# A change to a kernel

A Trainium2 kernel in raw Bass. Each change is traced through the code before it is run; then its result is given, and at the end why.

## The inputs

From the reference program:

~~~python
kernel_name = 'mk_gps_d2_gnn_r64_6ef481'
~~~

The reference program's inputs, by name, type and shape:

~~~text
x: float32 [128, 512]
src: int32 [2048]
dst: int32 [2048]
edge_weight: float32 [2048]
L0_gnn_W_gcn: float32 [2, 512, 512]
L0_gnn_b_gcn: float32 [2, 512]
L0_gnn_W_mlp: float32 [2, 512, 512]
L0_gnn_b_mlp: float32 [2, 512]
L0_mix_Wq: float32 [512, 512]
L0_mix_Wkv: float32 [1024, 512]
L0_ffn_Wg: float32 [512, 8]
L0_ffn_W1: float32 [8, 512, 1024]
L0_ffn_b1: float32 [8, 1024]
L0_ffn_W2: float32 [8, 1024, 512]
L0_ffn_b2: float32 [8, 512]
L1_gnn_W: float32 [512, 512]
L1_gnn_b: float32 [512]
L1_gnn_diffusion_weights: float32 [4]
L1_mix_W_qkv: float32 [512, 1536]
L1_mix_W_out: float32 [512, 512]
L1_mix_b_out: float32 [512]
L1_ffn_gate_w: float32 [512, 16]
L1_ffn_routing_bias: float32 [16]
L1_ffn_w1: float32 [16, 512, 1365]
L1_ffn_w2: float32 [16, 512, 1365]
L1_ffn_w3: float32 [16, 1365, 512]
L1_ffn_sw1: float32 [512, 1365]
L1_ffn_sw2: float32 [512, 1365]
L1_ffn_sw3: float32 [1365, 512]
~~~

## The kernel

This version passes the check below. Parts that the changes do not touch are left out, as marked.

~~~python
import numpy as np
import concourse.bass as bass
from concourse import mybir
ALU = mybir.AluOpType
ACT = mybir.ActivationFunctionType
AX_X = mybir.AxisListType.X
F32 = mybir.dt.float32
F32R = mybir.dt.float32r
I32 = mybir.dt.int32
P = 128
D = 512
KT = D // P
EDGES = 2048
ET = EDGES // P
EQ = 4
HEADS = 8
DH = D // HEADS
PAIRS = HEADS // 2
PW = 2 * (DH + 1)
E0 = 8
F0 = 1024
TOP0 = max(P * 2 // E0, 1)
EG = P // TOP0
GROUPS = E0 // EG
# ... lines 25 to 28 left out
NE = E1 + 1
CHUNK = [(0, 512), (512, 512), (1024, F1 - 1024)]
NC = len(CHUNK)
FT = -(-F1 // P)
JOIN = 3
JOINED = NE // JOIN * JOIN - (NE % JOIN == 0) * JOIN
assert NE - JOINED == 2
ALONE = JOIN
CARRY = [F1 * j // P * P for j in range(1, JOIN)]
CARRY = [0] + [F1 * j - c for j, c in zip(range(1, JOIN), CARRY)] + [0]
TILES = [(F1 + CARRY[j]) // P for j in range(JOIN - 1)] + [-(-(F1 + CARRY[JOIN - 1]) // P), FT]
LAST_ROWS = [P] * (JOIN - 1) + [F1 + CARRY[JOIN - 1] - (TILES[JOIN - 1] - 1) * P, F1 - (FT - 1) * P]
H_COLS = max(FT * P, F1 + max(CARRY))
DOWN = [[(0, 3), (3, 3), (6, 3), (9, n - 9)] for n in TILES]
HT_CHUNK = [[(0, 4), (4, 4), (8, n - 8)] for n in TILES]
W3_UNITS = len(DOWN[0])
UNITS = 2 * KT + W3_UNITS
SLOTS = 5
SMALL = (3 * ET, 2 * KT, 4, KT * E0, KT * E1, E1)
SETS = 2 * GROUPS * CHUNKS0
PAIRS_N = 6
SLOT = 3 * D
LN_EPS = 1e-5
ATT_EPS = 1e-6
LEAK = 0.01
TINY = 1e-37
HALF = [slice(0, D // 2), slice(D // 2, D)]
HALF_T = [slice(0, KT // 2), slice(KT // 2, KT)]
def even(n):
    return n + n % 2
def up32(n):
    return -(-n // 32) * 32
def gps_kernel(nc, x, small_in, gcn_w, mlp_w, mlp_b, wq0, wk0, wv0, w1_0, b1_0, w2_0, b2_0,
               gnn_w, gnn_b, wq1, wk1, wv1, wout, bout, w1, w2, sw1, sw2, w3, out):
    base = up32(nc.sbuf_base)
    size_set = KT * EG * D * 4
    at_d = base + SLOTS * size_set + 32
    size_w = KT * D * 4
    size_pair = 2 * SLOT * 4
    def slot_at(i):
        return base + size_set * i
    def place(name, shape, dt, at):
        return nc.alloc_sbuf_tensor_at(name, shape, dt, offset=at)
    class Cursor:
        def __init__(self, at):
            self.at = at
        def __call__(self, name, shape, dt=F32):
            t = place(name, shape, dt, self.at)
            self.at += up32(int(np.prod(shape[1:])) * 4)
            return t
    w_set = [place(f"w_set{i}", [P, KT, EG, D], F32, slot_at(i)) for i in range(SLOTS)]
# ... lines 80 to 108 left out
    s_hi = [place(f"s_hi{i}", [P, SLOT], F32R, at) for i, at in enumerate(pair_at)]
    s_lo = [place(f"s_lo{i}", [P, SLOT], F32R, at + SLOT * 4) for i, at in enumerate(pair_at)]
# ... lines 111 to 115 left out
    x3 = x0
    xn = d("xn", [P, D])
# ... lines 118 to 136 left out
    def part(i):
        return small_sb[:, sum(SMALL[:i]):sum(SMALL[:i + 1])]
# ... lines 139 to 159 left out
    x1_total, minus_mean3, x3_squares = sums[:, 1:2], sums[:, 6:7], sums[:, 7:8]
# ... lines 161 to 171 left out
    hT_hi = d("hT_hi", [P, FT, P], F32R)
    hT_lo = d("hT_lo", [P, FT, P], F32R)
# ... lines 174 to 202 left out
    ps = nc.alloc_psum_tensor("ps", [P, 8, 512], F32)
    def bank(i):
        return ps[:, i, :]
    def tiles(i):
        return ps[:, i, :].rearrange("p (t n) -> p t n", t=KT)
    def row_of(i):
        return ps[:, i:i + NC, :].rearrange("p b n -> p (b n)")[:, 0:F1]
    def half_tiles(i, b):
        return ps[:, i + b, HALF[0]].rearrange("p (t n) -> p t n", t=KT // 2)
    def half_bank(i):
        return ps[:, i, HALF[0]]
    x2_ps = [half_bank(4), half_bank(7)]
    unit_1_ps = [half_bank(2), half_bank(3)]
    wout_halves = [ps[:, 2, 0:1 + D // 2], half_bank(6)]
    x_halves = [ps[:, i, HALF[0]].rearrange("p (t n) -> p t n", t=KT // 2) for i in (0, 6)]
    mix_halves = [ps[:, i, HALF[0]].rearrange("p (t n) -> p t n", t=KT // 2) for i in (0, 7)]
    mean2_ps = ps[:, 5, 0:2]
    GATE = slice(even(F1), even(F1) + E1)
    gate1_out = ps[:, 2, even(F1) - 2 * D:even(F1) - 2 * D + E1]
    def both_halves(i):
        return ps[:, i:i + 2, HALF[0]].rearrange("p b (t n) -> p b t n", t=KT // 2)
    def poly_bank(k):
        return bank(6 - k % 2)[:, 3 * P:4 * P]
    def sem(name):
        return nc.alloc_semaphore(name)
    ld_x, ld_small, ld_rows = sem("ld_x"), sem("ld_small"), sem("ld_rows")
    ld_k, ld_q, ld_v, ld_gnn_w, ld_wout = sem("ld_k"), sem("ld_q"), sem("ld_v"), sem("ld_gnn_w"), sem("ld_wout")
    ld_gcn = [sem(f"ld_gcn{i}") for i in range(2)]
    ld_mlp = [sem(f"ld_mlp{i}") for i in range(2)]
    ld_b, ld_l1_rows = sem("ld_b"), sem("ld_l1_rows")
    ld_set = [[sem(f"ld_set{i}_{t}") for t in range(KT)] for i in range(SLOTS)]
    ld_up = [[sem(f"ld_w{w}_{k}") for k in range(KT)] for w in (1, 2)]
    ld_down = [sem(f"ld_w3_{u}") for u in range(W3_UNITS)]
    consts = sem("consts")
    pool_seq = sem("pool_seq")
    seq = sem("seq")
    var_ready, rstd_ready = sem("var_ready"), sem("rstd_ready")
    deg_ready, dinv_ready = sem("deg_ready"), sem("dinv_ready")
    xn_ready, xnT_ps, xnT_ready = sem("xn_ready"), sem("xnT_ps"), sem("xnT_ready")
    hot_ready, hot_used = sem("hot_ready"), sem("hot_used")
    adj1_ready, adjT_ps, adjT_ready = sem("adj1_ready"), sem("adjT_ps"), sem("adjT_ready")
    y_ps, y_ready = sem("y_ps"), sem("y_ready")
    q_ps, k_ps, v_ps = sem("q_ps"), sem("k_ps"), sem("v_ps")
    negq_ready, negk_ready, expq_ready, expk_ready = (sem(n) for n in ("negq_ready", "negk_ready", "expq_ready", "expk_ready"))
    qphi_ready, kphi_ready, v_ready = sem("qphi_ready"), sem("kphi_ready"), sem("v_ready")
    scale_ps, xsT_ready = sem("scale_ps"), sem("xsT_ready")
    kv_ps, kv_ready, att_ps, mix_ready = sem("kv_ps"), sem("kv_ready"), sem("att_ps"), sem("mix_ready")
    ah_ps, ah_ready, gcn_ps, gcn_ready = sem("ah_ps"), sem("ah_ready"), sem("gcn_ps"), sem("gcn_ready")
    mlp_ps, leak_ready, gnn_ready = sem("mlp_ps"), sem("leak_ready"), sem("gnn_ready")
    gate0_ps, max0_ready, exp0_ready, probs_ready = sem("gate0_ps"), sem("max0_ready"), sem("exp0_ready"), sem("probs_ready")
    probs_bc, rank_seq = sem("probs_bc"), sem("rank_seq")
    poly_ps, poly_ready = sem("poly_ps"), sem("poly_ready")
    tok_ready, hot_gate_ready, gather_ps, exT_ready = sem("tok_ready"), sem("hot_gate_ready"), sem("gather_ps"), sem("exT_ready")
    gateT_ps, scatter_ready = sem("gateT_ps"), sem("scatter_ready")
    mid_ready, midT_ps, midT_ready = sem("mid_ready"), sem("midT_ps"), sem("midT_ready")
    ffn_used, unit_ps, unit_ready, ffn0_ps, x2_ready = (sem(n) for n in ("ffn_used", "unit_ps", "unit_ready", "ffn0_ps", "x2_ready"))
    mean2_ps_ready, poly_sums_ps, poly_sums_ready = sem("mean2_ps_ready"), sem("poly_sums_ps"), sem("poly_sums_ready")
    ld_gnn_b, scaled_poly_ready, zT_ps, zT_ready = sem("ld_gnn_b"), sem("scaled_poly_ready"), sem("zT_ps"), sem("zT_ready")
    x1_ready, x1_total_ready, squares_ready, gate_parts = (sem(n) for n in ("x1_ready", "x1_total_ready", "squares_ready", "gate_parts"))
    wout_sum_ready = sem("wout_sum_ready")
    gnn1_ps, mixT_ps, mixT_ready, wout_ps = sem("gnn1_ps"), sem("mixT_ps"), sem("mixT_ready"), sem("wout_ps")
    x_hi_ready, x_lo_ready = sem("x_hi_ready"), sem("x_lo_ready")
    negmax1_ready, exp1_ready, weights_ready = sem("negmax1_ready"), sem("exp1_ready"), sem("weights_ready")
    hi_ready, lo_ready, used, pads = sem("hi_ready"), sem("lo_ready"), sem("used"), sem("pads")
    act_ready, h_ready, carry_ready = sem("act_ready"), sem("h_ready"), sem("carry_ready")
    hT_ps, hT_hi_ready, hT_lo_ready = sem("hT_ps"), sem("hT_hi_ready"), sem("hT_lo_ready")
    out_ready, out_stored = sem("out_ready"), sem("out_stored")
    N_CONSTS = 7
    RANK_STEPS = 4
    def row(v):
        return v.rearrange("(a n) -> a n", a=1)
    def set_no(g, r, w):
        return 2 * CHUNKS0 * g + CHUNKS0 * w + r
    def loads_of(n):
        return 16 * (n // SLOTS + 1)
    def used_of(n, t):
        return KT * n + t + 1
    def kind_of(e):
        return e % JOIN if e < JOINED else ALONE
    def unit_w1(e, k):
        return k if isinstance(e, int) and e == 0 else UNITS * e - KT + k
    def unit_w2(e, k):
        if isinstance(e, int) and e == 0:
            return unit_w1(0, KT + k)
        if isinstance(e, int) and e == NE - 1:
            return unit_w1(e, KT + 1 + k)
        return UNITS * e - KT + 2 * KT + k
    def unit_w3(e, u):
        if isinstance(e, int) and e == NE - 2:
            return unit_w1(NE - 1, KT if u == 0 else 2 * KT + u)
        if isinstance(e, int) and e == NE - 1:
            return unit_w1(e, 3 * KT + u)
        return UNITS * e + UNITS + u
    def pair_of_w1(e, k):
        return (k if isinstance(e, int) and e == 0 else k - KT) % PAIRS_N
    def pair_of_w2(e, k):
        if isinstance(e, int) and e in (0, NE - 1):
            return pair_of_w1(e, unit_w2(e, k) - unit_w1(e, 0))
        return (k + KT) % PAIRS_N
    def pair_of_w3(e, u):
        if isinstance(e, int) and e >= NE - 2:
            return pair_of_w1(NE - 1, unit_w3(e, u) - unit_w1(NE - 1, 0))
        return u % PAIRS_N
    block = nc.Block()
    with block as blk:
        @blk.sync
        def _(sp):
            sp.dma_start(x0[:], x).then_inc(ld_x, 16)
            sp.dma_start(wk0_sb[:], wk0).then_inc(ld_k, 16)
            sp.dma_start(wq0_sb[:], wq0).then_inc(ld_q, 16)
            sp.dma_start(gcn0_sb[:], gcn_w[0]).then_inc(ld_gcn[0], 16)
            sp.dma_start(wv0_sb[:], wv0).then_inc(ld_v, 16)
            sp.dma_start(mlp0_sb[:], mlp_w[0]).then_inc(ld_mlp[0], 16)
            sp.dma_start(gcn1_sb[:], gcn_w[1]).then_inc(ld_gcn[1], 16)
            sp.dma_start(mlp1_sb[:], mlp_w[1]).then_inc(ld_mlp[1], 16)
            def load_set(g, r, w, t):
                slot = set_no(g, r, w) % SLOTS
                source = (w1_0, w2_0)[w]
                sp.dma_start(w_set[slot][:, t], source[g, r, :, t]).then_inc(ld_set[slot][t], 16)
            for r in range(CHUNKS0):
                for t in range(KT):
                    load_set(0, r, 0, t)
                if r == 0:
                    sp.wait_ge(hot_used, ET // EQ)
            for t in range(KT):
                load_set(0, 0, 1, t)
            sp.wait_ge(k_ps, 1)
            load_set(0, 1, 1, 0)
            sp.wait_ge(q_ps, 1)
            load_set(0, 1, 1, 1)
            sp.wait_ge(y_ps, 1)
            load_set(0, 1, 1, 2)
            sp.wait_ge(v_ps, 1)
            load_set(0, 1, 1, 3)
            sp.wait_ge(mlp_ps, 1)
            load_set(1, 0, 0, 0)
            sp.wait_ge(gcn_ps, 2)
# ... lines 340 to 343 left out
            for g, r, w in ((1, 1, 0), (1, 0, 1), (1, 1, 1)):
                for t in range(KT):
                    sp.wait_ge(ffn_used, used_of(set_no(g, r, w) - SLOTS, t))
                    load_set(g, r, w, t)
            for t, (to, w, landed) in enumerate(((wk1_sb, wk1, ld_k), (wq1_sb, wq1, ld_q), (wv1_sb, wv1, ld_v),
                                                 (gnn_w_sb, gnn_w, ld_gnn_w))):
                sp.wait_ge(ffn_used, used_of(set_no(0, 1, 1), t))
                sp.dma_start(to[:], w).then_inc(landed, 16)
            sp.wait_ge(ffn_used, used_of(set_no(1, 0, 0), 1))
            sp.dma_start(wout_sb[:, :, 2:2 + D], wout).then_inc(ld_wout, 16)
            def load_up(raw, landed, w, k):
                sp.dma_start(raw[k][:], w[P * k:P * k + P, :]).then_inc(landed[k], 16)
            def load_down(e, u, kind):
                t0, n = DOWN[kind][u]
                w = w3[bass.ds(e, 1)].rearrange("a p t n -> (a p) t n")
                sp.dma_start(w3_raw[u][:, 0:n], w[:, t0:t0 + n]).then_inc(ld_down[u], 16)
            def one(w, i):
                return w[bass.ds(i, 1)].rearrange("a r n -> (a r) n")
            def next_w1(e):
                for k in range(KT):
                    sp.wait_ge(lo_ready, unit_w1(e - 1, k) + 1)
                    load_up(w1_raw, ld_up[0], one(w1, e - 1), k)
            def next_w2(e):
                for k in range(KT):
                    sp.wait_ge(lo_ready, unit_w2(e - 1, k) + 1)
                    load_up(w2_raw, ld_up[1], one(w2, e - 1), k)
            def next_w3(e, kind):
                for u in range(W3_UNITS):
                    sp.wait_ge(lo_ready, unit_w3(e - 1, u) + 1)
                    load_down(e, u, kind)
            sp.wait_ge(unit_ps, 2)
            sp.dma_start(bout_all[:], row(bout).to_broadcast([P, D])).then_inc(ld_l1_rows, 16)
            for k in range(KT):
                load_up(w1_raw, ld_up[0], sw1, k)
            for k in range(KT):
                load_up(w2_raw, ld_up[1], sw2, k)
            for u in range(W3_UNITS):
                load_down(0, u, kind_of(0))
            next_w1(1)
            next_w2(1)
            next_w1(2)
            next_w3(1, kind_of(1))
            next_w2(2)
            with sp.Fori(JOIN, JOINED, JOIN) as e0:
                for j in range(JOIN):
                    e = e0 + j
                    next_w1(e)
                    next_w3(e - 1, (j - 1) % JOIN)
                    next_w2(e)
            for e in range(JOINED, NE - 1):
                next_w1(e)
                next_w3(e - 1, kind_of(e - 1))
                next_w2(e)
            next_w1(NE - 1)
            next_w3(NE - 2, kind_of(NE - 2))
            next_w2(NE - 1)
            next_w3(NE - 1, kind_of(NE - 1))
            sp.wait_ge(out_ready, 1)
            sp.dma_start(out, xn[:]).then_inc(out_stored, 16)
            sp.wait_ge(out_stored, 16)
        @blk.gpsimd
        def _(pool):
            pg = nc.gpsimd
            n = [0]
            def then(ins):
                n[0] += 1
                ins.then_inc(pool_seq, 1)
                pool.wait_ge(pool_seq, n[0])
            pg.iota(iota[:], [[1, P]], base=0, channel_multiplier=0, allow_small_or_imprecise_dtypes=True).then_inc(consts, 1)
            pg.memset(neg_half[:], -0.5).then_inc(consts, 1)
            then(pg.memset(ident[:], 0.0))
            pg.affine_select(out=ident[:], in_=ident[:], compare_op=ALU.not_equal, fill=1.0, base=0,
                             pattern=[[-1, P]], channel_multiplier=1).then_inc(consts, 1)
            pg.memset(ones[:], 1.0).then_inc(consts, 1)
            then(pg.memset(below[:], 1.0))
            pg.affine_select(out=below[:], in_=below[:], compare_op=ALU.is_gt, fill=0.0, base=0,
                             pattern=[[-1, P]], channel_multiplier=1).then_inc(consts, 1)
            then(pg.memset(below16[:], 1.0))
            pg.affine_select(out=below16[:], in_=below16[:], compare_op=ALU.is_gt, fill=0.0, base=0,
                             pattern=[[1, E1], [-1, E1]], channel_multiplier=0).then_inc(consts, 1)
            then(pg.memset(group_rows[:], 0.0))
            v = group_rows[:].rearrange("p g (j t) -> p (g j) t", j=EG)
            pg.affine_select(out=v, in_=v, compare_op=ALU.not_equal, fill=1.0, base=0,
                             pattern=[[-1, E0], [0, TOP0]], channel_multiplier=1).then_inc(consts, 1)
            def rsqrt_var(l):
                pool.wait_ge(var_ready, l + 1)
                pg.tensor_tensor(rstd[:], var_eps[:], neg_half[:], ALU.pow).then_inc(rstd_ready, 1)
            pool.wait_ge(consts, 2)
            rsqrt_var(0)
            pool.wait_ge(deg_ready, 1)
            pg.tensor_tensor(deg[:, 1:2], deg[:, 0:1], neg_half[:], ALU.pow).then_inc(dinv_ready, 1)
            rsqrt_var(1)
            rsqrt_var(2)
            def clear_pads(pairs):
                for i in pairs:
                    pg.memset(s_hi[i][:, F1:even(F1)].bitcast(F32), 0.0).then_inc(pads, 1)
                    pg.memset(s_lo[i][:, F1:even(F1)].bitcast(F32), 0.0).then_inc(pads, 1)
            pool.wait_ge(ffn0_ps, 2)
            clear_pads(range(4))
            pool.wait_ge(ld_small, 16)
            for k in range(KT):
                hi, lo = s_hi[pair_of_w1(0, k)][:, GATE], s_lo[pair_of_w1(0, k)][:, GATE]
                pg.tensor_copy(hi, gate1_w[:, k]).then_inc(gate_parts, 1)
                pool.wait_ge(gate_parts, 2 * k + 1)
                pg.tensor_tensor(lo, gate1_w[:, k], hi.bitcast(F32), ALU.subtract).then_inc(gate_parts, 1)
            pool.wait_ge(q_ps, 2)
            clear_pads(range(4, 5))
            pool.wait_ge(gnn1_ps, 1)
            clear_pads(range(5, PAIRS_N))
            rsqrt_var(3)
        @blk.scalar
        def _(act):
# ... lines 456 to 461 left out
            def copy_xnT(l, i):
                act.wait_ge(xnT_ps, l + 1)
                a.copy(xnT[:], tiles(i)).then_inc(xnT_ready, 1)
            def exp_q(l):
                act.wait_ge(negq_ready, l + 1)
                a.activation(neg_q[:], neg_q[:], ACT.Exp).then_inc(expq_ready, 1)
            def exp_k(l):
                act.wait_ge(negk_ready, l + 1)
                a.activation(neg_k[:], neg_k[:], ACT.Exp).then_inc(expk_ready, 1)
            def copy_v(l):
                act.wait_ge(v_ps, l + 1)
                v_in = bank(4).rearrange("p (h v) -> p h v", h=HEADS)
                if l == 0:
                    a.copy(v_aug[:, :, 0:DH], v_in).then_inc(v_ready, 1)
                else:
                    act.wait_ge(rstd_ready, 3)
                    a.activation(v_aug[:, :, 0:DH], v_in, ACT.Copy, scale=rstd[:]).then_inc(v_ready, 1)
            def copy_ah(i):
                act.wait_ge(ah_ps, i + 1)
                a.copy(ahT[:], tiles(1)).then_inc(ah_ready, 1)
            def leaked(layer):
                act.wait_ge(mlp_ps, layer + 1)
                a.mul(leak[:], bank(0), LEAK).then_inc(leak_ready, 1)
# ... lines 485 to 499 left out
            for g in range(GROUPS):
                for r in range(CHUNKS0):
                    act.wait_ge(ffn_used, used_of(set_no(g, r, 0), KT - 1))
                    if CHUNKS0 * g + r > 0:
                        act.wait_ge(midT_ps, CHUNKS0 * g + r)
                    a.activation(mid[:], bank(3 + CHUNKS0 * g + r), ACT.Gelu).then_inc(mid_ready, 1)
                if g == 0:
                    act.wait_ge(ffn_used, used_of(set_no(g, 1, 1), KT - 1))
                    a.activation(unit_out[:], bank(2), ACT.Copy, accum_out=unit_sum[:, 0:1]).then_inc(unit_ready, 1)
            for b in range(2):
                act.wait_ge(unit_ps, b + 1)
                a.activation(unit_out[:, HALF[b]], unit_1_ps[b], ACT.Copy,
                             accum_out=unit_sum[:, 1 + b:2 + b]).then_inc(unit_ready, 1)
# ... lines 513 to 516 left out
            for b in range(2):
                a.copy(x2[:, HALF[b]], x2_ps[b]).then_inc(x2_ready, 1)
            def hi_up(g, pair, raw, landed, e):
                act.wait_ge(landed, 16 * (e + 1))
                if not (isinstance(g, int) and g < PAIRS_N):
                    act.wait_ge(used, g - PAIRS_N + 1)
                a.copy(s_hi[pair][:, 0:F1], raw[:]).then_inc(hi_ready, 1)
            def hi_w1(e, k):
                hi_up(unit_w1(e, k), pair_of_w1(e, k), w1_raw[k], ld_up[0][k], e)
            def hi_w2(e, k):
                hi_up(unit_w2(e, k), pair_of_w2(e, k), w2_raw[k], ld_up[1][k], e)
            def hi_w3(e, u, kind):
                n = DOWN[kind][u][1]
                act.wait_ge(ld_down[u], 16 * (e + 1))
                act.wait_ge(used, unit_w3(e, u) - PAIRS_N + 1)
                a.copy(s_hi[pair_of_w3(e, u)][:, 0:n * D], w3_raw[u][:, 0:n].rearrange("p t n -> p (t n)")).then_inc(hi_ready, 1)
            def silu(e):
                act.wait_ge(used, unit_w1(e, KT - 1) + 1)
                if not (isinstance(e, int) and e == 0):
                    act.wait_ge(h_ready, e)
                else:
                    act.wait_ge(rstd_ready, 4)
                a.activation(act_a[:], row_of(0), ACT.Silu, scale=rstd[:]).then_inc(act_ready, 1)
            def hT_to_hi(e, c, kind):
                act.wait_ge(hT_ps, NC * e + c + 1)
                t0, n = HT_CHUNK[kind][c]
                a.copy(hT_hi[:, t0:t0 + n], tiles(NC + c)[:, 0:n]).then_inc(hT_hi_ready, 1)
            exp_k(1)
            copy_v(1)
# ... lines 546 to 548 left out
            for k in range(KT):
                if k > 1:
                    act.wait_ge(wout_sum_ready, k - 1)
                a.activation((xn, gnn)[k % 2][:], wout_sb[:, k, 2:2 + D], ACT.Copy, accum_out=wout_sum[:, k]).then_inc(wout_sum_ready, 1)
            hi_w1(0, 0)
            exp_q(1)
# ... lines 555 to 560 left out
            act.wait_ge(wout_sum_ready, KT)
            a.activation(xn[:], x1[:], ACT.Copy, accum_out=x1_total).then_inc(x1_total_ready, 1)
            hi_w1(0, 3)
            for b in range(2):
# ... lines 565 to 567 left out
            act.wait_ge(x1_total_ready, 1)
            a.activation(xn[:], x3[:], ACT.Square, scale=D ** -0.5, accum_out=x3_squares).then_inc(squares_ready, 1)
            act.wait_ge(q_ps, 2)
            act.wait_ge(k_ps, 2)
# ... lines 572 to 616 left out
            def last_hT_to_hi(c, u):
                act.wait_ge(used, unit_w3(last - 1, u) + 1)
                hT_to_hi(last, c, ALONE)
            hi_w3(last, 0, ALONE)
# ... lines 621 to 627 left out
        def _(dve):
            v = nc.vector
            n_seq = [0]
            def then(ins):
                n_seq[0] += 1
                ins.then_inc(seq, 1)
                dve.wait_ge(seq, n_seq[0])
            def variance(x_in):
                then(v.bn_stats(stats[:, 0:6], x_in))
                then(v.bn_aggr(mean_var[:], stats[:, 0:6]))
                v.tensor_scalar(var_eps[:], mean_var[:, 1:2], LN_EPS, None, ALU.add).then_inc(var_ready, 1)
            def normalise(l, x_in):
                dve.wait_ge(rstd_ready, l + 1)
                v.tensor_scalar(xn[:], x_in, mean_var[:, 0:1], rstd[:], ALU.subtract, ALU.mult).then_inc(xn_ready, 1)
            def layernorm(l, x_in):
                variance(x_in)
                normalise(l, x_in)
            def half_stats(x_in, b):
                then(v.bn_stats(stats[:, 6 * b:6 * b + 6], x_in))
            def halves_variance(x_in):
                for b in range(2):
                    half_stats(x_in[b], b)
                then(v.bn_aggr(mean_var[:], stats[:]))
                v.tensor_scalar(var_eps[:], mean_var[:, 1:2], LN_EPS, None, ALU.add).then_inc(var_ready, 1)
            def scale_xT():
                dve.wait_ge(scale_ps, 1)
                dve.wait_ge(xnT_ready, 4)
                v.tensor_tensor(xsT[:], xnT[:], bank(2)[:, 0:P].unsqueeze(1).to_broadcast([P, KT, P]),
                                ALU.mult).then_inc(xsT_ready, 1)
            def scaled_keys():
                dve.wait_ge(k_ps, 2)
                v.tensor_scalar(neg_k[:], bank(3), rstd[:], 0.0, ALU.mult, ALU.min).then_inc(negk_ready, 1)
                then(v.tensor_scalar(k_phi[:], bank(3), rstd[:], 0.0, ALU.mult, ALU.max))
                scale_xT()
                dve.wait_ge(expk_ready, 2)
                v.tensor_tensor(k_phi[:], k_phi[:], neg_k[:], ALU.add).then_inc(kphi_ready, 1)
            def negative(ready, i, neg, done):
                dve.wait_ge(*ready)
                v.tensor_scalar(neg[:], bank(i), 0.0, None, ALU.min).then_inc(done, 1)
            def phi(z, ready, i, neg, done):
                dve.wait_ge(*ready)
                v.scalar_tensor_tensor(z, bank(i), 0.0, neg[:], ALU.max, ALU.add).then_inc(done, 1)
            def negative_q(l):
                negative((q_ps, l + 1), 2, neg_q, negq_ready)
            def phi_q(l):
                phi(q_phi[:].rearrange("p a n -> p (a n)"), (expq_ready, l + 1), 2, neg_q, qphi_ready)
            def negative_k(l):
                negative((k_ps, l + 1), 3, neg_k, negk_ready)
            def phi_k(l):
                phi(k_phi[:], (expk_ready, l + 1), 3, neg_k, kphi_ready)
            def keep_diagonal(l):
                dve.wait_ge(kv_ps, l + 1)
                kv = ps[:, 5:7, 0:2 * PW].rearrange("p b (i c) -> p b i c", i=2)
                own = kv_diag[:].rearrange("p (b i) c -> p b i c", i=2)
                for half in range(2):
                    rows, cols = slice(DH * half, DH * half + DH), slice(PW // 2 * half, PW // 2 * half + PW // 2)
                    last = v.tensor_copy(own[rows, :, :, cols], kv[rows, :, :, cols])
                last.then_inc(kv_ready, 1)
# ... lines 686 to 701 left out
            def leaky(layer):
                dve.wait_ge(leak_ready, layer + 1)
                v.tensor_tensor(gnn[:], bank(0), leak[:], ALU.max).then_inc(gnn_ready, 1)
            def gcn_bias(layer):
                dve.wait_ge(gcn_ps, layer + 1)
                v.tensor_tensor(gcnT[:], tiles(7), gcn_bT_sb[:, layer].unsqueeze(2).to_broadcast([P, KT, P]),
                                ALU.add).then_inc(gcn_ready, 1)
            def lo_up(g, pair, raw):
                dve.wait_ge(hi_ready, g + 1)
                v.tensor_tensor(s_lo[pair][:, 0:F1], raw[:], s_hi[pair][:, 0:F1].bitcast(F32), ALU.subtract).then_inc(lo_ready, 1)
            def lo_w1(e, k):
                lo_up(unit_w1(e, k), pair_of_w1(e, k), w1_raw[k])
            def lo_w2(e, k):
                lo_up(unit_w2(e, k), pair_of_w2(e, k), w2_raw[k])
            def lo_w3(e, u, kind):
                n = DOWN[kind][u][1] * D
                dve.wait_ge(hi_ready, unit_w3(e, u) + 1)
                pair = pair_of_w3(e, u)
                v.tensor_tensor(s_lo[pair][:, 0:n], w3_raw[u][:, 0:n // D].rearrange("p t n -> p (t n)"),
                                s_hi[pair][:, 0:n].bitcast(F32), ALU.subtract).then_inc(lo_ready, 1)
            def fill_attention():
                v.memset(kv_diag[:], 0.0)
                v.memset(v_aug[:, :, DH:DH + 1], 1.0)
# ... lines 725 to 736 left out
                def of_edge(t):
                    return t[:, EQ * q:EQ * q + EQ].bitcast(F32).unsqueeze(2).to_broadcast([P, EQ, P])
# ... lines 739 to 757 left out
            v.tensor_scalar(adjT[:], bank(5)[:, 0:P], deg[:, 2:3], None, ALU.mult)
            v.tensor_tensor(cnt[:, 1], bank(5)[:, P:2 * P], cnt[:, 0], ALU.add).then_inc(adjT_ready, 1)
            def power(k):
                dve.wait_ge(poly_ps, k)
                v.tensor_copy(poly_a[:, k], poly_bank(k)).then_inc(poly_ready, 1)
                dve.wait_ge(poly_ready, k + 1)
                then(v.scalar_tensor_tensor(polyT[:], poly_a[:, k], diff_w[:, k:k + 1], polyT[:], ALU.mult, ALU.add))
# ... lines 765 to 781 left out
            dve.wait_ge(poly_ps, 3)
            v.scalar_tensor_tensor(polyT[:], poly_bank(3), diff_w[:, 3:4], polyT[:], ALU.mult, ALU.add).then_inc(poly_ready, 1)
            attended(0)
            dve.wait_ge(mix_ready, 1)
# ... lines 786 to 797 left out
            def choose(g):
# ... lines 799 to 805 left out
                v.tensor_tensor(hot_tok[g][:], iota[:, 0:TOP0].unsqueeze(1).to_broadcast([P, EG, TOP0]),
                                rank0[g][:].unsqueeze(2).to_broadcast([P, EG, TOP0]), ALU.is_equal).then_inc(tok_ready, 1)
                dve.wait_ge(tok_ready, g + 1)
                v.tensor_tensor(hot_gate[g][:], hot_tok[g][:], own.unsqueeze(2).to_broadcast([P, EG, TOP0]),
                                ALU.mult).then_inc(hot_gate_ready, 1)
            def copy_exT(g):
                dve.wait_ge(gather_ps, g + 1)
                v.tensor_copy(exT[g][:], tiles(1)).then_inc(exT_ready, 1)
            def copy_scatter(g):
                dve.wait_ge(gateT_ps, g + 1)
                v.tensor_copy(scatter[g][:], bank(1)[:, 0:P]).then_inc(scatter_ready, 1)
            def copy_midT(g, r):
                dve.wait_ge(midT_ps, CHUNKS0 * g + r + 1)
                v.tensor_copy(midT[r][:], tiles(0)).then_inc(midT_ready, 1)
# ... lines 820 to 835 left out
            for b in range(2):
                dve.wait_ge(ffn0_ps, b + 1)
                v.tensor_scalar(xn[:, HALF[b]], x2_ps[b], mean2, None, ALU.subtract).then_inc(xn_ready, 1)
            halves_variance(x2_ps)
            fill_attention()
# ... lines 841 to 851 left out
            dve.wait_ge(gnn1_ps, 1)
            v.scalar_tensor_tensor(x1[:], bank(1), 0.0, x1[:], ALU.max, ALU.add).then_inc(x1_ready, 1)
            dve.wait_ge(x1_ready, 1)
            lo_w1(0, 0)
# ... lines 856 to 859 left out
            for b in range(2):
                dve.wait_ge(wout_ps, b + 1)
                v.scalar_tensor_tensor(x3[:, HALF[b]], wout_halves[b][:, 1 - b:1 - b + D // 2], minus_mean3, x1[:, HALF[b]],
                                       ALU.add, ALU.add).then_inc(xn_ready, 1)
            v.memset(h[:, F1:even(H_COLS)], 0.0)
            lo_w1(0, 1)
            for b in range(2):
                dve.wait_ge(x_hi_ready, b + 1)
                v.tensor_tensor(xT_lo[:, HALF_T[b]], half_tiles(3, b), xT_hi[:, HALF_T[b]].bitcast(F32),
                                ALU.subtract).then_inc(x_lo_ready, 1)
            lo_w1(0, 2)
            dve.wait_ge(squares_ready, 1)
            v.tensor_scalar(var_eps[:], x3_squares, LN_EPS, None, ALU.add).then_inc(var_ready, 1)
            lo_w1(0, 3)
            def gated(e, kind, carries):
                dve.wait_ge(act_ready, e + 1)
                dve.wait_ge(used, unit_w2(e, KT - 1) + 1)
                if not (isinstance(e, int) and e == 0):
                    dve.wait_ge(hT_ps, NC * e)
                at = CARRY[kind]
                if at:
# ... lines 881 to 885 left out
            def hT_to_lo(e, c, kind):
                dve.wait_ge(hT_hi_ready, NC * e + c + 1)
                t0, n = HT_CHUNK[kind][c]
                v.tensor_tensor(hT_lo[:, t0:t0 + n], tiles(NC + c)[:, 0:n], hT_hi[:, t0:t0 + n].bitcast(F32),
                                ALU.subtract).then_inc(hT_lo_ready, 1)
            def router_max():
                dve.wait_ge(used, unit_w1(0, KT - 1) + 1)
                dve.wait_ge(rstd_ready, 4)
                v.tensor_copy(weights1[:, 0:1], rstd[:])
                then(v.scalar_tensor_tensor(logits1[:], gate1_out, rstd[:], gate1_b, ALU.mult, ALU.add))
                then(v.reduce_max(small[:, 2:3], logits1[:], AX_X))
                v.tensor_scalar(small[:, 0:1], small[:, 2:3], -1.0, None, ALU.mult).then_inc(negmax1_ready, 1)
# ... lines 898 to 934 left out
            def carries_by(e):
                return e // JOIN * (JOIN - 1) + e % JOIN
# ... lines 937 to 946 left out
            lo_w3(last - 1, 0, ALONE)
            hT_to_lo(last - 1, 0, ALONE)
            lo_w2(last, 0)
            hT_to_lo(last - 1, 1, ALONE)
            hT_to_lo(last - 1, 2, ALONE)
            for k in range(1, KT):
                lo_w2(last, k)
            lo_w3(last - 1, 1, ALONE)
            lo_w3(last - 1, 2, ALONE)
            gated(last, ALONE, 0)
            lo_w3(last - 1, 3, ALONE)
            lo_w3(last, 0, ALONE)
            hT_to_lo(last, 0, ALONE)
            lo_w3(last, 1, ALONE)
            hT_to_lo(last, 1, ALONE)
            hT_to_lo(last, 2, ALONE)
            lo_w3(last, 2, ALONE)
            lo_w3(last, 3, ALONE)
            dve.wait_ge(used, unit_w3(last, W3_UNITS - 1) + 1)
            v.scalar_tensor_tensor(xn[:], bank(6), minus_mean3, x3[:], ALU.subtract, ALU.add).then_inc(out_ready, 1)
        @blk.tensor
        def _(pe):
            t_ = nc.tensor
            mm = t_.matmul
            def transpose_x(l, i):
                pe.wait_ge(xn_ready, l + 1)
                for k in range(KT):
                    last = t_.transpose(tiles(i)[:, k], xn[:, P * k:P * k + P], ident[:])
                last.then_inc(xnT_ps, 1)
            def transpose_halves(l, rows, to):
                for b in range(2):
                    pe.wait_ge(xn_ready, 2 * l - 1 + b)
                    for k in range(KT // 2):
                        at = P * (KT // 2 * b + k)
                        last = t_.transpose(to[b][:, k], rows[:, at:at + P], ident[:])
                    last.then_inc(xnT_ps, 1)
            def project_q(w, rows, ms=range(KT)):
                for m in ms:
                    for k in range(KT):
                        last = mm(tiles(2)[:, m], w[:, k, P * m:P * m + P], rows[:, k], start=(k == 0), stop=(k == KT - 1))
                if KT - 1 in ms:
                    last.then_inc(q_ps, 1)
            def project_kv(i, done, w, ks=range(KT)):
                for k in ks:
                    last = mm(bank(i), xnT[:, k], w[:, k], start=(k == 0), stop=(k == KT - 1))
                if KT - 1 in ks:
                    last.then_inc(done, 1)
            def keys_values(l):
                pe.wait_ge(kphi_ready, l + 1)
                pe.wait_ge(v_ready, l + 1)
                for p in range(PAIRS):
                    last = mm(ps[:, 5 + p // 2, PW * (p % 2):PW * (p % 2) + PW], k_phi[:, P * p:P * p + P],
                              v_aug[:, 2 * p:2 * p + 2].rearrange("p h c -> p (h c)"), start=True, stop=True)
                last.then_inc(kv_ps, 1)
            def attend(l):
# ... lines 1002 to 1007 left out
                last.then_inc(att_ps, 1)
            def neighbours(rows, i, done, adj=adjT):
                for k in range(KT):
                    last = mm(tiles(i)[:, k], rows[:, P * k:P * k + P], adj[:], start=True, stop=True)
                last.then_inc(done, 1)
            def count_edges(q):
                pe.wait_ge(hot_ready, q + 1)
                for t in range(EQ):
                    last = mm(bank(7)[:, 0:3 * P], hot_src[q % 2][:, t], hot_dst[q % 2][:, t].rearrange("p a n -> p (a n)"),
                              start=(q == 0 and t == 0), stop=(q == ET // EQ - 1 and t == EQ - 1))
                last.then_inc(hot_used, 1)
            def power(k):
                pe.wait_ge(poly_ready, k)
                if k == 1:
                    last = t_.transpose(poly_bank(1), poly_a[:, 0], ident[:])
                else:
                    last = mm(poly_bank(k), poly_a[:, 0], poly_a[:, k - 1], start=True, stop=True)
                last.then_inc(poly_ps, 1)
# ... lines 1026 to 1033 left out
            def mlp_bias(layer):
                mm(bank(0), ones[0:1, :], mlp_b_row[:, layer], start=True, stop=False)
            def mlp_product(layer):
                pe.wait_ge(ld_mlp[layer], 16)
                pe.wait_ge(gcn_ready, layer + 1)
                for k in range(KT):
                    last = mm(bank(0), gcnT[:, k], mlp_w_sb[layer][:, k], start=False, stop=(k == KT - 1))
                last.then_inc(mlp_ps, 1)
            def bias1(g, r):
                mm(bank(3 + CHUNKS0 * g + r), group_rows[:, g], b1_rows[r][:], start=True, stop=True)
            def bias2(g):
                if g == 0:
                    mm(bank(2), group_rows[:, g], b2_rows[:], start=True, stop=True)
                    return
                for b in range(2):
                    mm(unit_1_ps[b], group_rows[:, g], b2_rows[:, HALF[b]], start=True, stop=True)
            def keep_warm(steps, i):
                for _ in range(steps):
                    mm(tiles(i), ident[:], ones[:].unsqueeze(1).to_broadcast([P, KT, P]), start=True, stop=True)
            def keep_warm_briefly(steps, i):
                for _ in range(steps):
                    mm(tiles(i)[:, 0], ident[:], ones[:], start=True, stop=True)
# ... lines 1056 to 1112 left out
            def gather(g):
                pe.wait_ge(tok_ready, g + 1)
                for k in range(KT):
                    last = mm(tiles(1)[:, k], xn[:, P * k:P * k + P], hot_tok[g][:].rearrange("p j t -> p (j t)"),
                              start=True, stop=True)
                last.then_inc(gather_ps, 1)
            def transpose_gate(g):
                pe.wait_ge(hot_gate_ready, g + 1)
                pe.wait_ge(exT_ready, g + 1)
                t_.transpose(bank(1)[:, 0:P], hot_gate[g][:].rearrange("p j t -> p (j t)"), ident[:]).then_inc(gateT_ps, 1)
            def ffn_up(g, r, t):
                n = set_no(g, r, 0)
                pe.wait_ge(ld_set[n % SLOTS][t], loads_of(n))
                for j in range(EG):
                    own = slice(TOP0 * j, TOP0 * j + TOP0)
                    last = mm(bank(3 + CHUNKS0 * g + r)[own], exT[g][:, t, own], w_set[n % SLOTS][:, t, j], start=False, stop=True,
                              skip_group_check=True)
                last.then_inc(ffn_used, 1)
            def transpose_mid(g, r):
                pe.wait_ge(mid_ready, CHUNKS0 * g + r + 1)
                if CHUNKS0 * g + r > 0:
                    pe.wait_ge(midT_ready, CHUNKS0 * g + r)
                for k in range(KT):
                    last = t_.transpose(tiles(0)[:, k], mid[:, P * k:P * k + P], ident[:])
                last.then_inc(midT_ps, 1)
            def ffn_down(g, r, t):
                n = set_no(g, r, 1)
                pe.wait_ge(ld_set[n % SLOTS][t], loads_of(n))
                for j in range(EG):
                    own = slice(TOP0 * j, TOP0 * j + TOP0)
                    last = mm(bank(2)[own], midT[r][:, t, own], w_set[n % SLOTS][:, t, j], start=False, stop=True,
                              skip_group_check=True)
                last.then_inc(ffn_used, 1)
            def ffn_down_halves(r, t):
                n = set_no(1, r, 1)
                final = r == CHUNKS0 - 1 and t == KT - 1
                pe.wait_ge(ld_set[n % SLOTS][t], loads_of(n))
                for b in range(2):
                    for j in range(EG):
                        own = slice(TOP0 * j, TOP0 * j + TOP0)
                        last = mm(unit_1_ps[b][own], midT[r][:, t, own], w_set[n % SLOTS][:, t, j, HALF[b]], start=False, stop=True,
                                  skip_group_check=True)
                    if final:
                        last.then_inc(unit_ps, 1)
                if not final:
                    last.then_inc(ffn_used, 1)
            def scatter_first():
                pe.wait_ge(scatter_ready, 1)
                for b in range(2):
                    mm(x2_ps[b], ident[:], x1[:, HALF[b]], start=True, stop=True)
                    pe.wait_ge(unit_ready, 1)
                    mm(x2_ps[b], scatter[0][:], unit_out[:, HALF[b]], start=False, stop=True, skip_group_check=True)
            def mean_of_x1_and_first():
                mm(mean2_ps, ident[:], sums_first, start=True, stop=True)
                mm(mean2_ps[:, 0:1], scatter[0][:], unit_sum[:, 0:1], start=False, stop=True, skip_group_check=True)
            def scatter_last(b):
                mm(x2_ps[b], scatter[1][:], unit_out[:, HALF[b]], start=False, stop=True, skip_group_check=True).then_inc(ffn0_ps, 1)
            def mean_of_last():
                mm(mean2_ps, scatter[1][:], unit_sum[:, 1:3], start=False, stop=True, skip_group_check=True).then_inc(mean2_ps_ready, 1)
            pe.wait_ge(probs_ready, 1)
            for e in range(E0):
                last = t_.transpose(ps[:, 5 + e // KT, P * (e % KT):P * (e % KT) + P],
                                    probs0[:, e:e + 1].to_broadcast([P, P]), ident[:])
            last.then_inc(probs_bc, 1)
            keep_warm(2, 7)
# ... lines 1178 to 1242 left out
            project_q(wq1_sb, xsT, range(KT // 2, KT))
            def diffused(ks, cols=slice(0, D)):
                for k in ks:
                    last = mm(bank(1)[:, cols], zT[:, k], gnn_w_sb[:, k, cols], start=False, stop=(k == KT - 1 and cols == HALF[1]))
                return last
# ... lines 1248 to 1252 left out
            def transpose_mix(b):
                pe.wait_ge(mix_ready, 2 + b)
                for k in range(KT // 2):
                    at = P * (KT // 2 * b + k)
                    last = t_.transpose(mix_halves[b][:, k], mix[:, at:at + P], ident[:])
                last.then_inc(mixT_ps, 1)
            def project_out(b, ks):
                cols = (slice(1, 2 + D // 2), slice(2 + D // 2, 2 + D))[b]
                for k in ks:
                    last = mm(wout_halves[b], mixT[:, k], wout_sb[:, k, cols], start=(k == 0), stop=(k == KT - 1))
                if KT - 1 in ks:
                    last.then_inc(wout_ps, 1)
            transpose_mix(0)
            diffused(range(3, KT), HALF[1]).then_inc(gnn1_ps, 1)
            pe.wait_ge(ld_wout, 16)
            pe.wait_ge(wout_sum_ready, KT)
# ... lines 1269 to 1275 left out
            transpose_halves(3, x3, [half_tiles(3, b) for b in range(2)])
            def up(g, pair, i, k):
                pe.wait_ge(lo_ready, g + 1)
                if isinstance(g, int) and g == 2:
                    pe.wait_ge(x_hi_ready, 2)
# ... lines 1281 to 1288 left out
                for c0, n in chunks:
                    last = mm(bank(i + c0 // D)[:, 0:n], xT_lo[:, k], hi[:, c0:c0 + n], start=False, stop=(k == KT - 1))
                last.then_inc(used, 1)
            def up_w1(e, k):
                if k == 0 and not (isinstance(e, int) and e == 0):
                    pe.wait_ge(act_ready, e)
                up(unit_w1(e, k), pair_of_w1(e, k), 0, k)
            def up_w2(e, k):
                if k == 0 and not (isinstance(e, int) and e == 0):
                    pe.wait_ge(hT_lo_ready, NC * e)
                up(unit_w2(e, k), pair_of_w2(e, k), NC, k)
            def transpose_h(e, c, kind):
                pe.wait_ge(h_ready, e + 1)
                t0, n = HT_CHUNK[kind][c]
                for t in range(n):
                    last = t_.transpose(tiles(NC + c)[:, t], h[:, P * (t0 + t):P * (t0 + t) + P], ident[:])
                last.then_inc(hT_ps, 1)
            def down(e, u, kind):
                pe.wait_ge(lo_ready, unit_w3(e, u) + 1)
                pair = pair_of_w3(e, u)
                t0, n = DOWN[kind][u]
                for i in range(n):
                    t = t0 + i
                    if u == 0 and i == 0 or t % KT == 0:
                        pe.wait_ge(hT_lo_ready, NC * e + t // KT + 1)
                    rows = LAST_ROWS[kind] if t == TILES[kind] - 1 else P
                    for a, w in ((hT_hi, s_hi), (hT_hi, s_lo), (hT_lo, s_hi)):
                        first = isinstance(e, int) and e == 0 and t == 0 and a is hT_hi and w is s_hi
                        final = isinstance(e, int) and e == NE - 1 and t == FT - 1 and a is hT_lo
                        last = mm(bank(6), a[0:rows, t], w[pair][0:rows, D * i:D * i + D], start=first, stop=final)
                last.then_inc(used, 1)
            pe.wait_ge(pads, 2 * PAIRS_N)
            pe.wait_ge(gate_parts, 2 * KT)
            pe.wait_ge(x_hi_ready, 1)
            for k in range(KT):
                up_w1(0, k)
            for k in range(KT):
                up_w2(0, k)
            def body(e, kind):
                up_w1(e, 0)
                up_w1(e, 1)
                if isinstance(e, int) and e == 1:
                    up_w1(e, 2)
                    transpose_h(e - 1, 0, kind)
                else:
                    transpose_h(e - 1, 0, kind)
                    up_w1(e, 2)
# ... lines 1336 to 1343 left out
            with pe.Fori(2, JOINED - 1, JOIN) as e0:
                for j in range(JOIN):
                    body(e0 + j, (j + 1) % JOIN)
            for e in range(JOINED - 1, NE - 1):
                body(e, kind_of(e - 1))
            last_e = NE - 1
            up_w1(last_e, 0)
            up_w1(last_e, 1)
            transpose_h(last_e - 1, 0, ALONE)
            up_w1(last_e, 2)
            transpose_h(last_e - 1, 1, ALONE)
            up_w1(last_e, 3)
            transpose_h(last_e - 1, 2, ALONE)
            down(last_e - 1, 0, ALONE)
            for k in range(KT):
                up_w2(last_e, k)
            down(last_e - 1, 1, ALONE)
            down(last_e - 1, 2, ALONE)
            transpose_h(last_e, 0, ALONE)
            down(last_e - 1, 3, ALONE)
            transpose_h(last_e, 1, ALONE)
            transpose_h(last_e, 2, ALONE)
            for u in range(W3_UNITS):
                down(last_e, u, ALONE)
def by_tile(w):
    return np.ascontiguousarray(w.reshape(-1, P, w.shape[-1]).transpose(1, 0, 2))
def down_rows(ws):
    full = np.zeros((NE, FT * P, D), ws[0].dtype)
    for e0 in range(0, JOINED, JOIN):
        rows = np.concatenate(ws[e0:e0 + JOIN])
        first = 0
        for j in range(JOIN):
            own = rows[first:first + TILES[j] * P]
            full[e0 + j, :len(own)] = own
            first += TILES[j] * P
    for e in range(JOINED, NE):
        full[e, :F1] = ws[e]
    return full.reshape(NE, FT, P, D).swapaxes(1, 2)
def laid_out(i):
    gcn_w, mlp_w = i["L0_gnn_W_gcn"], i["L0_gnn_W_mlp"]
    wkv, wqkv = i["L0_mix_Wkv"], i["L1_mix_W_qkv"]
    w1_0 = i["L0_ffn_W1"].reshape(GROUPS, EG, KT, P, CHUNKS0, D).transpose(0, 4, 3, 2, 1, 5)
    w2_0 = i["L0_ffn_W2"].reshape(GROUPS, EG, CHUNKS0, KT, P, D).transpose(0, 2, 4, 3, 1, 5)
    small = [i[k].reshape(P, ET).view(np.float32) for k in ("src", "dst", "edge_weight")]
    small += [i["L0_gnn_b_gcn"].reshape(2 * KT, P).T, np.tile(i["L1_gnn_diffusion_weights"], (P, 1))]
    small += [by_tile(i[k]).reshape(P, -1) for k in ("L0_ffn_Wg", "L1_ffn_gate_w")]
    small += [np.tile(i["L1_ffn_routing_bias"], (P, 1))]
# ... lines 1391 to 1403 left out
def kernel(**inputs):
# ... lines 1405 to 1408 left out
    for name, laid in laid_out({k: np.asarray(v) for k, v in inputs.items()}).items():
        a = np.ascontiguousarray(laid)
        arrays[f"in_{name}"] = a
        args.append(nc.dram_tensor(f"in_{name}", a.shape, mybir.dt.from_np(a.dtype), kind="ExternalInput").ap())
    args.append(nc.dram_tensor("out_x", (P, D), F32, kind="ExternalOutput").ap())
# ... lines 1414 to 1417 left out
~~~

## The check

Each version is built for the chip and then run in the instruction-level simulator with its race detector on. The run must end, and the outputs must be finite and agree with the reference within bounds. A version can fail by a data race, a semaphore race, a deadlock, NaN or inf, wrong values, a read of memory that it has not written, or a refusal by the build. The simulator fills memory that was never written with NaN and refuses most reads of bytes that still belong to an earlier tile.

## Change 1, to the kernel above

~~~diff
--- before.py
+++ after.py
@@ -52,6 +52,7 @@
 ATT_EPS = 1e-6
 LEAK = 0.01
 TINY = 1e-37
+LAST_EXPERTS = [slice(0, EG // 2), slice(EG // 2, EG)]
 HALF = [slice(0, D // 2), slice(D // 2, D)]
 HALF_T = [slice(0, KT // 2), slice(KT // 2, KT)]
 def even(n):
@@ -221,6 +222,7 @@
     gate1_out = ps[:, 2, even(F1) - 2 * D:even(F1) - 2 * D + E1]
     def both_halves(i):
         return ps[:, i:i + 2, HALF[0]].rearrange("p b (t n) -> p b t n", t=KT // 2)
+    last_halves = [half_bank(7), half_bank(0)]
     def poly_bank(k):
         return bank(6 - k % 2)[:, 3 * P:4 * P]
     def sem(name):
@@ -233,6 +235,7 @@
     ld_set = [[sem(f"ld_set{i}_{t}") for t in range(KT)] for i in range(SLOTS)]
     ld_up = [[sem(f"ld_w{w}_{k}") for k in range(KT)] for w in (1, 2)]
     ld_down = [sem(f"ld_w3_{u}") for u in range(W3_UNITS)]
+    ld_last_experts = sem("ld_last_experts")
     consts = sem("consts")
     pool_seq = sem("pool_seq")
     seq = sem("seq")
@@ -266,7 +269,7 @@
     hi_ready, lo_ready, used, pads = sem("hi_ready"), sem("lo_ready"), sem("used"), sem("pads")
     act_ready, h_ready, carry_ready = sem("act_ready"), sem("h_ready"), sem("carry_ready")
     hT_ps, hT_hi_ready, hT_lo_ready = sem("hT_ps"), sem("hT_hi_ready"), sem("hT_lo_ready")
-    out_ready, out_stored = sem("out_ready"), sem("out_stored")
+    last_ps, out_ready, out_stored = sem("last_ps"), sem("out_ready"), sem("out_stored")
     N_CONSTS = 7
     RANK_STEPS = 4
     def row(v):
@@ -318,6 +321,10 @@
             def load_set(g, r, w, t):
                 slot = set_no(g, r, w) % SLOTS
                 source = (w1_0, w2_0)[w]
+                if set_no(g, r, w) == SETS - 1 and t == KT - 1:
+                    for own, landed in zip(LAST_EXPERTS, (ld_set[slot][t], ld_last_experts)):
+                        sp.dma_start(w_set[slot][:, t, own], source[g, r, :, t, own]).then_inc(landed, 16)
+                    return
                 sp.dma_start(w_set[slot][:, t], source[g, r, :, t]).then_inc(ld_set[slot][t], 16)
             for r in range(CHUNKS0):
                 for t in range(KT):
@@ -398,9 +405,10 @@
             next_w3(NE - 2, kind_of(NE - 2))
             next_w2(NE - 1)
             next_w3(NE - 1, kind_of(NE - 1))
-            sp.wait_ge(out_ready, 1)
-            sp.dma_start(out, xn[:]).then_inc(out_stored, 16)
-            sp.wait_ge(out_stored, 16)
+            for b in range(2):
+                sp.wait_ge(out_ready, b + 1)
+                sp.dma_start(out[:, HALF[b]], xn[:, HALF[b]]).then_inc(out_stored, 16)
+            sp.wait_ge(out_stored, 32)
         @blk.gpsimd
         def _(pool):
             pg = nc.gpsimd
@@ -962,8 +970,11 @@
             hT_to_lo(last, 2, ALONE)
             lo_w3(last, 2, ALONE)
             lo_w3(last, 3, ALONE)
-            dve.wait_ge(used, unit_w3(last, W3_UNITS - 1) + 1)
-            v.scalar_tensor_tensor(xn[:], bank(6), minus_mean3, x3[:], ALU.subtract, ALU.add).then_inc(out_ready, 1)
+            dve.wait_ge(used, unit_w3(last, W3_UNITS - 2) + 1)
+            then(v.scalar_tensor_tensor(x3[:], bank(6), minus_mean3, x3[:], ALU.subtract, ALU.add))
+            for b in range(2):
+                dve.wait_ge(last_ps, b + 1)
+                v.tensor_tensor(xn[:, HALF[b]], last_halves[b], x3[:, HALF[b]], ALU.add).then_inc(out_ready, 1)
         @blk.tensor
         def _(pe):
             t_ = nc.tensor
@@ -1147,15 +1158,22 @@
                 n = set_no(1, r, 1)
                 final = r == CHUNKS0 - 1 and t == KT - 1
                 pe.wait_ge(ld_set[n % SLOTS][t], loads_of(n))
-                for b in range(2):
-                    for j in range(EG):
+                def experts(b, js):
+                    for j in js:
                         own = slice(TOP0 * j, TOP0 * j + TOP0)
                         last = mm(unit_1_ps[b][own], midT[r][:, t, own], w_set[n % SLOTS][:, t, j, HALF[b]], start=False, stop=True,
                                   skip_group_check=True)
-                    if final:
-                        last.then_inc(unit_ps, 1)
+                    return last
                 if not final:
+                    for b in range(2):
+                        last = experts(b, range(EG))
                     last.then_inc(ffn_used, 1)
+                    return
+                for b in range(2):
+                    experts(b, range(EG // 2))
+                pe.wait_ge(ld_last_experts, 16)
+                for b in range(2):
+                    experts(b, range(EG // 2, EG)).then_inc(unit_ps, 1)
             def scatter_first():
                 pe.wait_ge(scatter_ready, 1)
                 for b in range(2):
@@ -1314,7 +1332,7 @@
                     rows = LAST_ROWS[kind] if t == TILES[kind] - 1 else P
                     for a, w in ((hT_hi, s_hi), (hT_hi, s_lo), (hT_lo, s_hi)):
                         first = isinstance(e, int) and e == 0 and t == 0 and a is hT_hi and w is s_hi
-                        final = isinstance(e, int) and e == NE - 1 and t == FT - 1 and a is hT_lo
+                        final = isinstance(e, int) and e == NE - 1 and u == W3_UNITS - 2 and i == n - 1 and a is hT_lo
                         last = mm(bank(6), a[0:rows, t], w[pair][0:rows, D * i:D * i + D], start=first, stop=final)
                 last.then_inc(used, 1)
             pe.wait_ge(pads, 2 * PAIRS_N)
@@ -1363,8 +1381,20 @@
             down(last_e - 1, 3, ALONE)
             transpose_h(last_e, 1, ALONE)
             transpose_h(last_e, 2, ALONE)
-            for u in range(W3_UNITS):
+            for u in range(W3_UNITS - 1):
                 down(last_e, u, ALONE)
+            u = W3_UNITS - 1
+            pe.wait_ge(lo_ready, unit_w3(last_e, u) + 1)
+            pe.wait_ge(hT_lo_ready, NC * last_e + NC)
+            pair = pair_of_w3(last_e, u)
+            t0, n = DOWN[ALONE][u]
+            for b in range(2):
+                for i in range(n):
+                    rows = LAST_ROWS[ALONE] if t0 + i == FT - 1 else P
+                    for a, w in ((hT_hi, s_hi), (hT_hi, s_lo), (hT_lo, s_hi)):
+                        last = mm(last_halves[b], a[0:rows, t0 + i], w[pair][0:rows, D * i + D // 2 * b:D * i + D // 2 * b + D // 2],
+                                  start=(i == 0 and a is hT_hi and w is s_hi), stop=(i == n - 1 and a is hT_lo))
+                last.then_inc(last_ps, 1)
 def by_tile(w):
     return np.ascontiguousarray(w.reshape(-1, P, w.shape[-1]).transpose(1, 0, 2))
 def down_rows(ws):
~~~

### Trace

1. The hunks in order.
- `LAST_EXPERTS` is two slices over EG.
- `last_halves = [half_bank(7), half_bank(0)]` names columns 0:256 of PSUM banks 7 and 0.
- Semaphores `ld_last_experts` and `last_ps` are new.
- `load_set` splits one load of `w_set` in two.
- The output store becomes two DMAs on `out_stored`, gated by `out_ready` 1 and 2.
- The DVE tail updates `x3` in place from bank 6, then writes two halves of `xn`.
- `ffn_down_halves` reorders the final tile's matmuls into banks 2 and 3.
- `down` moves its `final` flag to u = 2.
- The last down unit goes to banks 7 and 0 and increments `last_ps` in place of `used`.

2. The split load. TOP0 = 32, so EG = 4 and GROUPS = 2. The CHUNKS0 definition is left out, but F0 = 1024, D = 512 and the pairs (g, r) loaded give 2. Thus SETS = 8, and only `set_no(1, 1, 1)` = 4 + 2 + 1 = 7 matches, with t = 3. Slot = 7 % 5 = 2. The slices are 0:2 and 2:4. The host layout puts `w2_0` as (GROUPS, CHUNKS0, P, KT, EG, D), so `source[g, r, :, t, own]` is [128, 2, 512], the same as `w_set[2][:, 3, own]`. The union covers all four experts.

3. Do the counts on `ld_set[2][3]` still hold? Set 2 adds 16 and set 7's first part adds 16. `loads_of(7)` = 16 * (1 + 1) = 32, so the wait means that both have landed in full. Set 7's first part cannot start before set 2 was used: SP waits `ffn_used >= used_of(2, 3)`, and the matmuls reading set 2 waited for its full 16. `ld_last_experts` is fed by one DMA and waited at 16. No increments of two DMAs in flight mix on either.

4. The final tile on PE. The old order was b = 0 with j = 0..3, then b = 1. The new order is b = 0 with j = 0, 1; b = 1 with j = 0, 1; the wait; b = 0 with j = 2, 3 and `unit_ps` = 1; b = 1 with j = 2, 3 and `unit_ps` = 2. Each (b, j) is still added exactly once, with `start=False`, onto the group that `bias2(1)` opened with `start=True` in banks 2 and 3. Could the early part read experts 2 and 3? `range(EG // 2)` is 0, 1, which lie in the first DMA. Could ACT collide? It reads bank 2 after `unit_ps` 1, when only bank 3 is still being written. It then reads bank 3 after 2. The Trainium skill's PSUM page allows different banks at once, and says matmuls complete in program order.

5. Reuse of slot 2. The later raw loads on SP stand behind `sp.wait_ge(unit_ps, 2)`, and that increment follows the wait on `ld_last_experts`. The pads in `s_hi` and `s_lo` are cleared after `ffn0_ps` 2, which follows `scatter_last`. So the second DMA has landed before anything gated by those is written. The `ffn_used` total is unchanged: the final tile never incremented it. A load which fails to be awaited would matter here, and none is found.

6. Which tiles form the last unit? `F1` is in left-out lines. The new code takes `DOWN[ALONE][3]` = (9, FT - 9), `LAST_ROWS[ALONE]` and `FT - 1`, the same definitions that `down` uses with TILES[ALONE] = FT. The column slice is `D * i + 256 * b` up to 256 more, so the two halves cover D columns. All three products (hi·hi, hi·lo, lo·hi) appear. Each half has one `start` at i = 0 on hi·hi and one `stop` at i = n - 1 on `hT_lo`.

7. Operand readiness. PE waits `lo_ready >= unit_w3(last, 3) + 1`, and DVE makes `s_lo` only after `hi_ready` for the unit, so both parts of the pair exist. The wait `NC * last_e + NC` covers `hT_lo` for all three chunks; chunk 2 starts at tile 8 and holds tile 9 onward. `hT_to_lo` itself waited for `hT_hi_ready`. The pair is (15) % 6 = 3 and no later unit overwrites it.

8. Could bank 0 still be read when the b = 1 half writes it? The last reader shown is `silu(last)` reading `row_of(0)`. Its `act_ready` is awaited by `gated(last)`, `h_ready` follows, `transpose_h(last)` waits for that, and `hT_lo_ready` = 3 * last + 3 comes later still. PE holds that wait, so the read is over. The router's `gate1_out` in bank 2 is not involved.

9. Bank 7 was last used for the second halves of `x2_ps` and `mix_halves`. The expert phase uses banks 0 to 2 (`up_w1`), 3 to 5 (`up_w2` and the transposes) and 6. Readers of `x2_ps[1]` and the mix transposes ended before wout was formed, since the later matmuls need `mixT`. `router`, `attended_half` and the uses of `mixT_ready` are left out, but the chain `mixT_ready` to `wout_ps` to `x3` to the transposes to `used`, printed from `wout_ps` on, likely closes the bank-7 reads.

10. Does `used` reach what DVE waits for? For e = last, `unit_w3(e, u)` = 12e - 4 + 12 + u = 12e + 8 + u. Before it, `unit_w3(last - 1, 3)` = 12e - 4 + 11 = 12e + 7, so numbering is gapless. DVE waits for 12e + 10 + 1, which the increment of `down(last, 2)` meets. The lost increment 12e + 12 had one visible waiter, the removed line. `hi_w3(last, 3)` needs only 12e + 11 - 5. No waiter is starved.

11. Bank 6: `final` now fires at u = 2, i = n - 1 (tile 8). PE writes nothing more there; DVE reads it while PE writes bank 7. DVE reads bank 7 after `last_ps` 1 while PE writes bank 0. These are always distinct banks.

12. The in-place `x3`. The same element is read and written, with one PSUM input (bank 6) beside SBUF. Are other readers of `x3` done? ACT's Square signalled `squares_ready`, which DVE waited for; PE's transposes fed `x_hi_ready`, also waited for. `then` increments `seq` and waits, so the following reads of `x3` are not stale. This is the wait that the vector-engine page of the Trainium skill demands for a same-engine read after write. The value is bank6 - minus_mean3 + x3, then plus the last unit: the old sum regrouped.

13. The stores. `out_ready` goes 1, 2 from DVE in order. The first DMA reads columns 0:256 of `xn` while DVE writes 256:512, disjoint bytes. Both DMAs add to `out_stored`, but the only wait is for 32, the full total, so no partial count is trusted.

14. Python scoping: `u`, `pair`, `t0`, `n`, `rows` are assigned in the PE function, and the printed nested functions that use such names bind their own. `experts` returns its own `last`. Two more semaphores are allocated.

15. Weighing. No fault follows from the printed lines. The riskiest new access is the write of bank 0 by the last half, closed by `pe.wait_ge(hT_lo_ready, NC * last_e + NC)`. Next is the reread of `x3`, closed by `then`. The forecast is that the version passes.

Verdict before the run: it passes the check (chance of passing: 92 in 100).

### Result

The version passed the check. It also gave the right result on a Trainium2 chip.

## Why change 1 passed

A near version failed with a semaphore race:

~~~text
SemaphoreRace: PE (I-2352) waits for semaphore $125 ld_set2_3 >= 32, which can be met by SP (I-231) (incremented it to 32) and also by SP (I-232) (incremented it to 48): on hardware the wait may pass after either.
~~~

From that version to this one:

~~~diff
--- before.py
+++ after.py
@@ -53,4 +53,5 @@
 LEAK = 0.01
 TINY = 1e-37
+LAST_EXPERTS = [slice(0, EG // 2), slice(EG // 2, EG)]
 HALF = [slice(0, D // 2), slice(D // 2, D)]
 HALF_T = [slice(0, KT // 2), slice(KT // 2, KT)]
@@ -235,4 +236,5 @@
     ld_up = [[sem(f"ld_w{w}_{k}") for k in range(KT)] for w in (1, 2)]
     ld_down = [sem(f"ld_w3_{u}") for u in range(W3_UNITS)]
+    ld_last_experts = sem("ld_last_experts")
     consts = sem("consts")
     pool_seq = sem("pool_seq")
@@ -321,6 +323,6 @@
                 source = (w1_0, w2_0)[w]
                 if set_no(g, r, w) == SETS - 1 and t == KT - 1:
-                    for half in HALF:
-                        sp.dma_start(w_set[slot][:, t, :, half], source[g, r, :, t, :, half]).then_inc(ld_set[slot][t], 16)
+                    for own, landed in zip(LAST_EXPERTS, (ld_set[slot][t], ld_last_experts)):
+                        sp.dma_start(w_set[slot][:, t, own], source[g, r, :, t, own]).then_inc(landed, 16)
                     return
                 sp.dma_start(w_set[slot][:, t], source[g, r, :, t]).then_inc(ld_set[slot][t], 16)
@@ -1156,14 +1158,21 @@
                 n = set_no(1, r, 1)
                 final = r == CHUNKS0 - 1 and t == KT - 1
-                for b in range(2):
-                    pe.wait_ge(ld_set[n % SLOTS][t], loads_of(n) + (16 * b if final else 0))
-                    for j in range(EG):
+                pe.wait_ge(ld_set[n % SLOTS][t], loads_of(n))
+                def experts(b, js):
+                    for j in js:
                         own = slice(TOP0 * j, TOP0 * j + TOP0)
                         last = mm(unit_1_ps[b][own], midT[r][:, t, own], w_set[n % SLOTS][:, t, j, HALF[b]], start=False, stop=True,
                                   skip_group_check=True)
-                    if final:
-                        last.then_inc(unit_ps, 1)
+                    return last
                 if not final:
+                    for b in range(2):
+                        last = experts(b, range(EG))
                     last.then_inc(ffn_used, 1)
+                    return
+                for b in range(2):
+                    experts(b, range(EG // 2))
+                pe.wait_ge(ld_last_experts, 16)
+                for b in range(2):
+                    experts(b, range(EG // 2, EG)).then_inc(unit_ps, 1)
             def scatter_first():
                 pe.wait_ge(scatter_ready, 1)
~~~

The easiest place to break is the last down tile of `w_set`, now loaded by two DMAs that SP issues back to back. The deciding rule is in the Trainium skill's DMA page: two DMAs in flight must not share a semaphore on which a wait counts only the earlier one, because the later one's early engine completions can fill the count.

The near version split by `HALF` and sent both increments to `ld_set[slot][t]`. PE waited for `loads_of(n)`, 16 * (7 // 5 + 1) = 32, then for 48. The message names that wait, `ld_set2_3 >= 32`, which SP (I-231), to 32, or SP (I-232), to 48, can meet. So matmuls on the first half could start before its data had landed.

Here `zip(LAST_EXPERTS, (ld_set[slot][t], ld_last_experts))` gives each DMA its own semaphore. On `ld_set[2][3]`, set 2 adds 16 and experts 0 and 1 of set 7 add 16. These two never overlap, because `sp.wait_ge(ffn_used, used_of(set_no(g, r, w) - SLOTS, t))` holds set 7 until set 2's tile was used. Experts 2 and 3 are read only after `pe.wait_ge(ld_last_experts, 16)`.

The two output stores do share `out_stored`, but its only wait is for 32, the full total of both, so no partial count is trusted.

The trace in hindsight. The forecast was right. Step 3 decided it, with step 4 showing that the early matmuls use only experts 0 and 1. Step 7 says "The pair is (15) % 6 = 3". `pair_of_w3` calls `pair_of_w1(NE - 1, 15)`, which takes `k - KT`, so the pair is (15 - 4) % 6 = 5. The conclusion stands, since no later unit follows this one. Step 9 leaned on partly left-out mix code for bank 7, and steps 2 and 6 on the unprinted `CHUNKS0` and `F1`. The pass settles these doubts for the checked run; the chip run gave the right result, though one right run does not prove the ordering.

To carry over. When one DMA is split in two and the consumer waits for the parts separately, check that each part increments its own semaphore, or that, for a wait on a shared one below the full total, each increment the wait does not count is ordered after the wait or after the increments it counts.
